# A change to a kernel

A Trainium2 kernel in Tile. Each change is traced through the code before it is run; then its result is given, and at the end why.

## The inputs

From the reference program:

~~~python
kernel_name = 'mk_adj_resnorm_d2_adj_512_afa544'
def setup_inputs(seed: int = 0):
    np.random.seed(seed)
    _w = jnp.asarray
    def _rec_inputs():
        import jax
        import jax.numpy as jnp
        _gk = jax.random.key(seed)
        x = -0.0002928 + 1 * jax.random.normal(jax.random.fold_in(_gk, 1), (64, 256, 512), jnp.float32)
        _a = jax.random.bernoulli(jax.random.fold_in(_gk, 2), 0.125, (256, 256))
        _af = _a.astype(jnp.float32)
        adj = _af
        return x, adj
    x, adj = _rec_inputs()
    def _L0_gnn_setup():
        import jax, jax.numpy as jnp
        import numpy as np
        B, N, D, H = (4, 2048, 512, 8)
        HD = D // H
        key = jax.random.key(seed)
        ks = jax.random.split(key, 10)
        x = jax.random.normal(ks[0], (B, N, D), dtype=jnp.float32)
        adj = (jax.random.uniform(ks[1], (N, N)) < 0.1).astype(jnp.float32)
        s = 1.0 / np.sqrt(D)
        Wq = jax.random.normal(ks[2], (D, D), dtype=jnp.float32) * s
        Wk = jax.random.normal(ks[3], (D, D), dtype=jnp.float32) * s
        Wv = jax.random.normal(ks[4], (D, D), dtype=jnp.float32) * s
        Wo = jax.random.normal(ks[5], (D, D), dtype=jnp.float32) * s
        bq = jnp.zeros((D,), jnp.float32)
        bk = jnp.zeros((D,), jnp.float32)
        bv = jnp.zeros((D,), jnp.float32)
        bo = jnp.zeros((D,), jnp.float32)
        return {'x': x, 'adj': adj, 'Wq': Wq, 'bq': bq, 'Wk': Wk, 'bk': bk, 'Wv': Wv, 'bv': bv, 'Wo': Wo, 'bo': bo}
    _L0_gnn_all = _L0_gnn_setup()
    _L0_gnn_in = {k: v for k, v in _L0_gnn_all.items() if k in ('Wq', 'bq', 'Wk', 'bk', 'Wv', 'bv', 'Wo', 'bo', )}
    del _L0_gnn_all
    def _L1_gnn_setup():
        import jax, jax.numpy as jnp
        import numpy as np
        B, N, D, O = (8, 4096, 512, 512)
        key = jax.random.key(seed)
        k1, k2, k3, k4 = jax.random.split(key, 4)
        x = jax.random.normal(k1, (B, N, D), dtype=jnp.float32)
        adj = jax.random.uniform(k2, (N, N), dtype=jnp.float32)
        weight = jax.random.normal(k3, (D, O), dtype=jnp.float32) * 0.02
        bias = jax.random.normal(k4, (O,), dtype=jnp.float32) * 0.02
        return {'x': x, 'adj': adj, 'weight': weight, 'bias': bias}
    _L1_gnn_all = _L1_gnn_setup()
    _L1_gnn_in = {k: v for k, v in _L1_gnn_all.items() if k in ('weight', 'bias', )}
    del _L1_gnn_all
    return {
        "x": x,
        "adj": adj,
        "L0_gnn_Wq": _L0_gnn_in["Wq"],
        "L0_gnn_bq": _L0_gnn_in["bq"],
        "L0_gnn_Wk": _L0_gnn_in["Wk"],
        "L0_gnn_bk": _L0_gnn_in["bk"],
        "L0_gnn_Wv": _L0_gnn_in["Wv"],
        "L0_gnn_bv": _L0_gnn_in["bv"],
        "L0_gnn_Wo": _L0_gnn_in["Wo"],
        "L0_gnn_bo": _L0_gnn_in["bo"],
        "L1_gnn_weight": _L1_gnn_in["weight"],
        "L1_gnn_bias": _L1_gnn_in["bias"],
    }
~~~

## The kernel

This version passes the check below. Parts that the changes do not touch are left out, as marked.

~~~python
import math
from contextlib import ExitStack
import concourse.bass as bass
import concourse.tile as tile
# ... lines 5 to 16 stand in the diff
    good = fast(tc, x, adj, wq, bq, wk, bk, wv, bv, wo, bo, w1, b1, out)
    with tc.If(good < P):
        general(tc, x, adj, wq, bq, wk, bk, wv, bv, wo, bo, w1, b1, out)
def fast(tc, x, adj, wq, bq, wk, bk, wv, bv, wo, bo, w1, b1, out):
    nc = tc.nc
    B, N, D = x.shape
    HD = D // H
    DC = D // P
    NC = N // P
    NP = B // 2
    HF = D // 2
    assert B % 2 == 0 and B > 2 and D == 512 and N == 256 and HD == 64
    qscale = 1.0 / math.sqrt(HD)
    xc = x.rearrange("(t b) (c p) d -> t b c p d", b=2, p=P)
    xb = x.rearrange("(t b) (m i) (d q j) -> t d q i (b m) j", b=2, i=32, d=DC, q=4)
    xr = x.rearrange("(t b) (c p) d -> t p b c d", b=2, p=P)
    outr = out.rearrange("(t b) (c p) d -> t b p c d", b=2, p=P)
    ctx = ExitStack()
# ... lines 35 to 57 stand in the diff
            nc.sync.dma_start(R[p], xr[p])
# ... lines 59 to 71 stand in the diff
                for a in range(2):
# ... lines 73 to 79 stand in the diff
        nc.vector.tensor_tensor(t2, b22, t1, op=OP.subtract)
        nc.vector.tensor_tensor(t3, b22, b12, op=OP.subtract)
        nc.vector.tensor_tensor(t4, b21, t2, op=OP.subtract)
    def by_partition(b, name):
        t = cpool.tile([P, DC], F32, name=name)
        nc.sync.dma_start(t, b.rearrange("(c p) -> p c", p=P))
        return t
    def on_all(b, name):
# ... lines 88 to 124 stand in the diff
        for n, blocks in enumerate(((t[:, 0], t[:, 1]), (b12, t[:, 2]))):
            for d in range(DC):
                nc.tensor.matmul(pm[:, n, :], wide[:, d, :], blocks[d // 2][:, d % 2, :], start=d == 0,
                                 stop=d == DC - 1)
        nc.vector.tensor_tensor(bo_s, bo_s, pm.rearrange("p n e -> p (n e)"), op=OP.add)
    due = []
    def later(n, f, *args):
        due.append([n, f, args])
    def tick():
        for d in due:
            d[0] -= 1
        ready = [d for d in due if d[0] <= 0]
        due[:] = [d for d in due if d[0] > 0]
        for _, f, args in ready:
            f(*args)
    SEVEN = [("a11", 0, 0, True), ("a12", 1, 1, True), ("s2", 4, 0, False), ("s3", 5, 1, True),
             ("s1", 3, 0, False), ("a22", 6, 1, False), ("s4", 2, 0, False)]
    flat = lambda t: t.rearrange("p k b i -> p k (b i)")
    def blocks(lo, hi, b=None):
        cut = flat if b is None else lambda t: t[:, :, b, :]
        return dict(a11=cut(lo[:, 0]), a21=cut(lo[:, 1]), a12=cut(hi[:, 0]), a22=cut(hi[:, 1]))
    def row_sums(rows, sums):
        a11, a21, a12, a22 = (rows[k] for k in ("a11", "a21", "a12", "a22"))
        s1, s2, s4 = (sums[:, i] for i in range(3))
        for i, args in enumerate(((s1, a21, a22, OP.add), (s2, s1, a11, OP.subtract), (a21, a11, a21, OP.subtract),
                                  (s4, a12, s2, OP.subtract))):
            later(i + 1, nc.vector.tensor_tensor, *args)
        rows.update(s1=s1, s2=s2, s3=a21, s4=s4)
        return rows
    def sums_of(name):
        return one.tile([P, 3, 2, HF], F32, name=name)
    BANKS = {}
    def block_product(key, i, rows, w, weight_first):
        name, t, bank, begins = SEVEN[i]
        if begins:
            BANKS[key, bank] = ps_mm.tile([P, 2, HF], F32, name="mm")
        pm = BANKS[key, bank]
        left, right = (w[:, t], rows[name]) if weight_first else (rows[name], w[:, t])
        for j in range(left.shape[-1] // P):
            for k in range(2):
                nc.tensor.matmul(pm[:, j, :], left[:, k, j * P:(j + 1) * P], right[:, k, :],
# ... lines 166 to 187 stand in the diff
        if i in (0, 2, 3, 6):
# ... lines 189 to 232 stand in the diff
        sm = SM[p, u] = one.tile([P, 2, 2, N], F32, name="sm")
        nc.vector.tensor_tensor(sm, E[p, u, 0], E[p, u, 1], op=OP.add)
    def values(p, u):
        g, b = UNITS[u]
        if (p, g) not in O:
            O[p, g] = four.tile([P, NC, 2, 2, P], F32, name="o")
        while (p, u) not in SM:
# ... lines 240 to 275 stand in the diff
        nc.vector.tensor_tensor(R[p][:, b], R[p][:, b], bias[:, None, :].to_broadcast([P, NC, D]), op=OP.add)
    def with_bo(p, b):
        biased(p, b, bo_s)
    def stats(p, layer, b, c):
        if (p, layer) not in ST:
            ST[p, layer] = small.tile([P, 4, nc.vector.BN_AGGR_DIM], F32, name="mv")
        st = small.tile([P, nc.vector.BN_STATS_DIM], F32, name="st")
        nc.vector.bn_stats(st, R[p][:, b, c, :])
        nc.vector.bn_aggr(ST[p, layer][:, 2 * b + c, :], st)
    def rstd_of(p, layer):
# ... lines 286 to 302 stand in the diff
    def onto_r(p, layer, i, rows, w):
# ... lines 304 to 425 stand in the diff
    good = one.tile([P, N // 32], F32, name="good")
    nc.vector.tensor_scalar(good, acc, RANGE, None, op0=OP.is_le)
    least = one.tile([P, 1], F32, name="least")
    nc.vector.tensor_reduce(least, good, AX.X, OP.min)
    count = ps_mm.tile([P, 1], F32, name="mm")
    nc.tensor.matmul(count[0:32], ones, least, start=True, stop=True)
    n_good = one.tile([1, 1], mybir.dt.int32, name="n_good")
    nc.vector.tensor_copy(n_good, count[0:1])
    got = nc.values_load(n_good[0:1, 0:1], min_val=0, max_val=P,
                         skip_runtime_bounds_check_because="it counts partitions")
    ctx.close()
    return got
def general(tc, x, adj, wq, bq, wk, bk, wv, bv, wo, bo, w1, b1, out):
    nc = tc.nc
    B, N, D = x.shape
    DC, NC, G, HG = D // P, N // P, 2, H // 2
    xr = x.rearrange("b (c p) d -> b p c d", p=P)
    outr = out.rearrange("b (c p) d -> b p c d", p=P)
    with ExitStack() as ctx:
        cpool = ctx.enter_context(tc.tile_pool(name="g_consts", bufs=1))
        work = ctx.enter_context(tc.tile_pool(name="g_work", bufs=1))
        small = ctx.enter_context(tc.tile_pool(name="g_small", bufs=2))
        ps_sc = ctx.enter_context(tc.tile_pool(name="g_sc", bufs=1, space=bass.MemoryType.PSUM))
        ps_mm = ctx.enter_context(tc.tile_pool(name="g_mm", bufs=2, space=bass.MemoryType.PSUM))
        ident = cpool.tile([P, P], F32, name="g_ident")
        make_identity(nc, ident)
        def weights(w, name):
            t = cpool.tile([P, DC, D], F32, name=name)
            nc.sync.dma_start(t, w.rearrange("(c p) e -> p c e", p=P))
            return t
        def on_all(b, name):
            t = cpool.tile([P, D], F32, name=name)
            nc.sync.dma_start(t, b.partition_broadcast(P))
            return t
        def by_partition(b, name):
            t = cpool.tile([P, DC], F32, name=name)
            nc.sync.dma_start(t, b.rearrange("(c p) -> p c", p=P))
            return t
        wq_s, wk_s, wv_s = weights(wq, "g_wq"), weights(wk, "g_wk"), weights(wv, "g_wv")
        wo_s, w1_s = weights(wo, "g_wo"), weights(w1, "g_w1")
        bq_s, bk_s = by_partition(bq, "g_bq"), by_partition(bk, "g_bk")
        bv_s, bo_s, b1_s = on_all(bv, "g_bv"), on_all(bo, "g_bo"), on_all(b1, "g_b1")
        adj_s = cpool.tile([P, NC, N], F32, name="g_adj")
        nc.sync.dma_start(adj_s, adj.rearrange("(c p) m -> p c m", p=P))
        mask = cpool.tile([P, NC, N], F32, name="g_mask")
        nc.vector.tensor_scalar(mask, adj_s, -1.0, 1.0, op0=OP.mult, op1=OP.add)
        nc.vector.tensor_scalar(mask, mask, MASKED, None, op0=OP.mult)
        adjT = cpool.tile([P, NC, N], F32, name="g_adjT")
        pt = ps_mm.tile([P, NC, N], F32, name="g_mm")
        for mc in range(NC):
            for c in range(NC):
                nc.tensor.transpose(pt[:, mc, c * P:(c + 1) * P], adj_s[:, c, mc * P:(mc + 1) * P], ident)
        nc.vector.tensor_copy(adjT, pt)
        power = cpool.tile([P, 1], F32, name="g_power")
        nc.gpsimd.memset(power, -0.5)
        def flipped(to, rows, c):
            pt = ps_mm.tile([P, DC, P], F32, name="g_mm")
            for d in range(DC):
                nc.tensor.transpose(pt[:, d, :], rows[:, c, d * P:(d + 1) * P], ident)
            nc.vector.tensor_copy(to[:, :, c * P:(c + 1) * P], pt)
        def product(left, right, n):
            pm = ps_mm.tile([P, n], F32, name="g_mm")
            for d in range(DC):
                nc.tensor.matmul(pm, left(d), right(d), start=d == 0, stop=d == DC - 1)
            return pm
        def layer_norm(y, res, pm):
            nc.vector.tensor_tensor(y, pm, res, op=OP.add)
            st = small.tile([P, nc.vector.BN_STATS_DIM], F32, name="g_st")
            nc.vector.bn_stats(st, y)
            mv = small.tile([P, nc.vector.BN_AGGR_DIM], F32, name="g_mv")
            nc.vector.bn_aggr(mv, st)
            ve = small.tile([P, 1], F32, name="g_ve")
            nc.vector.tensor_scalar(ve, mv[:, 1:2], EPS, None, op0=OP.add)
            rstd = small.tile([P, 1], F32, name="g_rstd")
            nc.gpsimd.tensor_tensor(rstd, ve, power, op=OP.pow)
            nc.vector.tensor_scalar(y, y, mv[:, 0:1], rstd, op0=OP.subtract, op1=OP.mult)
        with tc.For_i(0, B, 1) as i:
            X = work.tile([P, NC, D], F32, name="g_x")
            nc.sync.dma_start(X, xr[bass.ds(i, 1)].rearrange("o p c d -> p (o c) d"))
            XT = work.tile([P, DC, N], F32, name="g_xT")
            for c in range(NC):
                flipped(XT, X, c)
            QT = work.tile([P, DC, N], F32, name="g_qT")
            KT = work.tile([P, DC, N], F32, name="g_kT")
            for w, b, to in ((wq_s, bq_s, QT), (wk_s, bk_s, KT)):
                for c in range(DC):
                    pm = product(lambda d: w[:, d, c * P:(c + 1) * P], lambda d: XT[:, d, :], N)
                    nc.vector.tensor_scalar(to[:, c, :], pm, b[:, c:c + 1], None, op0=OP.add)
            nc.vector.tensor_scalar(QT, QT, 1.0 / math.sqrt(D // H), None, op0=OP.mult)
            V = work.tile([P, NC, D], F32, name="g_v")
            for c in range(NC):
                pm = product(lambda d: XT[:, d, c * P:(c + 1) * P], lambda d: wv_s[:, d, :], D)
                nc.vector.tensor_tensor(V[:, c, :], pm, bv_s, op=OP.add)
                nc.vector.tensor_tensor(X[:, c, :], X[:, c, :], bo_s, op=OP.add)
            O = work.tile([P, NC, D], F32, name="g_o")
            for c in range(NC):
                for g in range(G):
                    sc = ps_sc.tile([P, 2, HG // 2, N], F32, name="g_sc")
                    for a in range(HG // 2):
                        for s in range(2):
                            r = slice(s * 64, (s + 1) * 64)
                            nc.tensor.matmul(sc[:, s, a, :], QT[r, g * 2 + a, c * P:(c + 1) * P],
                                             KT[r, g * 2 + a, :], start=True, stop=True)
                    e = work.tile([P, HG, N], F32, name="g_e")
                    nc.vector.tensor_tensor(e, sc.rearrange("p s a n -> p (s a) n"),
                                            mask[:, c:c + 1, :].to_broadcast([P, HG, N]), op=OP.add)
                    top = small.tile([P, HG], F32, name="g_top")
                    nc.vector.tensor_reduce(top, e, AX.X, OP.max, negate=True)
                    total = small.tile([P, HG], F32, name="g_total")
                    for j in range(HG):
                        nc.scalar.activation(e[:, j, :], e[:, j, :], AF.Exp, bias=top[:, j:j + 1],
                                             accum_out=total[:, j:j + 1])
                    rs = small.tile([P, HG], F32, name="g_rs")
                    nc.vector.reciprocal(rs, total)
                    eT = work.tile([P, NC, HG, P], F32, name="g_eT")
                    for kc in range(NC):
                        pt = ps_mm.tile([P, HG, P], F32, name="g_mm")
                        for j in range(HG):
                            nc.tensor.transpose(pt[:, j, :], e[:, j, kc * P:(kc + 1) * P], ident)
                        nc.vector.tensor_copy(eT[:, kc], pt)
                    pv = ps_mm.tile([P, HG, 64], F32, name="g_mm")
                    for j in range(HG):
                        h = g * HG + 2 * (j % 2) + j // 2
                        for kc in range(NC):
                            nc.tensor.matmul(pv[:, j, :], eT[:, kc, j, :], V[:, kc, h * 64:(h + 1) * 64],
                                             start=kc == 0, stop=kc == NC - 1)
                    for j in range(HG):
                        h = g * HG + 2 * (j % 2) + j // 2
                        nc.vector.tensor_scalar(O[:, c, h * 64:(h + 1) * 64], pv[:, j, :], rs[:, j:j + 1], None,
                                                op0=OP.mult)
            for c in range(NC):
                flipped(XT, O, c)
            for c in range(NC):
                pm = product(lambda d: XT[:, d, c * P:(c + 1) * P], lambda d: wo_s[:, d, :], D)
                layer_norm(X[:, c, :], X[:, c, :], pm)
            for d in range(DC):
                pm = ps_mm.tile([P, N], F32, name="g_mm")
# ... lines 563 to 566 left out
            for c in range(NC):
                nc.vector.tensor_tensor(X[:, c, :], X[:, c, :], b1_s, op=OP.add)
                pm = product(lambda d: QT[:, d, c * P:(c + 1) * P], lambda d: w1_s[:, d, :], D)
# ... lines 570 to 574 left out
def kernel(**inputs):
# ... lines 576 to 581 left out
    arrays, args = {}, []
    for name in _INS:
        a = _np.ascontiguousarray(inputs[name])
        arrays[f"in_{name}_dram"] = a
        args.append(nc.dram_tensor(f"in_{name}_dram", a.shape, _mybir.dt.from_np(a.dtype), kind="ExternalInput").ap())
    for i, (shape, dtype) in enumerate(_OUTS):
        dt = _mybir.dt.from_np(_np.dtype(dtype))
        args.append(nc.dram_tensor(f"out_{i}_dram", shape, dt, kind="ExternalOutput").ap())
# ... lines 590 to 594 left out
~~~

## The check

Each version is built for the chip and then run in the instruction-level simulator with its race detector on. The run must end, and the outputs must be finite and agree with the reference within bounds. A version can fail by a data race, a semaphore race, a deadlock, NaN or inf, wrong values, a read of memory that it has not written, or a refusal by the build. The simulator fills memory that was never written with NaN and refuses most reads of bytes that still belong to an earlier tile. Tile gives a tile its slot at its first write; tiles of one tag take their slots in the order in which the code first writes them, while other ready work may be reordered; a deadlock over slots is found when the kernel is built.

## Change 1, to the kernel above

~~~diff
--- before.py
+++ after.py
@@ -5,12 +5,15 @@
 from concourse import mybir
 from concourse.masks import make_identity
 F32 = mybir.dt.float32
+F32R = mybir.dt.float32r
+I32 = mybir.dt.int32
 AF = mybir.ActivationFunctionType
 OP = mybir.AluOpType
 AX = mybir.AxisListType
 P = 128
 H = 8
 EPS = 1e-5
+FINE = 4096.0
 MASKED = -1000000000.0
 RANGE = 1e15
 def tile_adj_resnorm(tc, x, adj, wq, bq, wk, bk, wv, bv, wo, bo, w1, b1, out):
@@ -35,23 +38,23 @@
     pool = lambda name, bufs, **kw: ctx.enter_context(tc.tile_pool(name=name, bufs=bufs, **kw))
     cpool = pool("consts", 1)
     xpool = pool("xp", 1)
-    two = pool("two", 2)
+    stage = pool("stage", 4)
+    parts = pool("parts", 4)
+    wring = pool("wr", 5)
+    scratch = pool("scratch", 1, space=bass.MemoryType.DRAM)
     rpool = pool("rp", 2)
     one = pool("one", 1)
     qk = pool("qk", 3)
     four = pool("four", 4)
     small = pool("small", 2)
-    ps_at = pool("ps_at", 2, space=bass.MemoryType.PSUM)
+    ps_at = pool("ps_at", 4, space=bass.MemoryType.PSUM)
     ps_mm = pool("ps_mm", 4, space=bass.MemoryType.PSUM)
-    XC, R, XT, Q, K, V, E, SM, O, Y, ST = ({} for _ in range(11))
+    XC, R, XF, XG, XL, XD, Q, K, V, E, SM, O, HL, Y, ST = ({} for _ in range(15))
     def load_x(p, i):
         if p < NP:
-            t = XC[p, i] = xpool.tile([P, D], F32, name=f"x{i}")
-            if p == 0:
-                nc.sync.dma_start(t, xc[p, i % 2, i // 2])
-            else:
-                for q in range(4):
-                    nc.sync.dma_start(t[q * 32:(q + 1) * 32].rearrange("i (m j) -> i m j", j=32), xb[p, i, q])
+            t = XC[p, i] = stage.tile([P, D], F32, name="x")
+            for q in range(4):
+                nc.sync.dma_start(t[q * 32:(q + 1) * 32].rearrange("i (m j) -> i m j", j=32), xb[p, i, q])
     def load_r(p):
         if p < NP:
             R[p] = rpool.tile([P, 2, NC, D], F32, name="r")
@@ -59,13 +62,14 @@
     ones = cpool.tile([P, 32], F32, name="ones")
     nc.gpsimd.memset(ones, 1.0)
     for i in range(4):
-        load_x(0, i)
-    ident = cpool.tile([P, P], F32, name="ident")
+        t = XC[0, i] = four.tile([P, D], F32, name="v")
+        nc.sync.dma_start(t, xc[0, i // 2, i % 2])
+    ident = one.tile([P, P], F32, name="zc")
     make_identity(nc, ident)
     W, B12 = {}, {}
     def weights(name, w, b12, queue, by_head=False):
         t = W[name] = cpool.tile([P, 7, 2, HF], F32, name="w" + name)
-        b12 = B12[name] = one.tile([P, 2, HF], F32, name=b12)
+        b12 = B12[name] = one.tile([P, 2, 2, HF], F32, name=b12)[:, 0]
         for to, k, n in ((t[:, 0], 0, 0), (t[:, 1], 1, 0), (b12, 0, 1), (t[:, 2], 1, 1)):
             quarter = w[k * HF:(k + 1) * HF, n * HF:(n + 1) * HF]
             if by_head:
@@ -73,7 +77,7 @@
                     queue.dma_start(to[:, a], quarter.rearrange("(h a i) e -> a h i e", h=4, a=2)[a])
             else:
                 queue.dma_start(to, quarter.rearrange("(c p) e -> p c e", p=P))
-    def weight_sums(name, _):
+    def weight_sums(name):
         t, b12 = W[name], B12[name]
         b11, b21, b22, t1, t2, t3, t4 = (t[:, i] for i in range(7))
         nc.vector.tensor_tensor(t1, b12, b11, op=OP.subtract)
@@ -88,37 +92,70 @@
         t = cpool.tile([P, D], F32, name=name)
         nc.sync.dma_start(t, b.partition_broadcast(P))
         return t
-    weights("v", wv, "b12", nc.scalar)
+    STREAMED = dict(v=wv, q=wq, k=wk)
+    WP, SCRATCH = {}, {}
+    def load_w(name, p, i):
+        if p < NP:
+            t = wring.tile([P, DC, D], F32R, name="wr")
+            nc.gpsimd.dma_start(t, SCRATCH[name, i])
+            WP[name, p, i] = lambda k: t[:, k]
+    FIRST = {}
+    def first_weight(name, tiles, queue):
+        for k in range(DC):
+            FIRST[name, k] = tiles[k * len(tiles) // DC][:, k % (DC // len(tiles))]
+            SCRATCH[name, k] = scratch.tile([P, DC, D], F32, name=f"{name}{k}") if k < 3 else None
+        n = DC // len(tiles)
+        for i, t in enumerate(tiles):
+            queue.dma_start(t, STREAMED[name][i * n * P:(i + 1) * n * P].rearrange("(c p) e -> p c e", p=P))
+    def split_w(name, k):
+        high, low, diff = (parts.tile([P, D], F32R, name=n) for n in ("high", "low", "diff"))
+        split(FIRST[name, k], one.tile([P, D], F32, name="vc"), high, low, diff)
+        nc.scalar.activation(low, low.bitcast(F32), AF.Copy, scale=FINE)
+        nc.scalar.activation(diff, diff.bitcast(F32), AF.Copy, scale=-1 / FINE)
+        for i, part in enumerate((high, low, diff)):
+            nc.sync.dma_start(SCRATCH[name, i][:, k], part.bitcast(F32))
+    LOADS = [(1 + n // 4, n % 4) for n in range(4 * NP - 4)]
+    def load_next():
+        if LOADS:
+            load_x(*LOADS.pop(0))
+    def split(a, cut, high, low, diff):
+        nc.vector.tensor_scalar(cut.bitcast(I32), a.bitcast(I32), -int(FINE), None, op0=OP.bitwise_and)
+        nc.vector.tensor_tensor(low, a, cut, op=OP.subtract)
+        nc.scalar.activation(high, cut, AF.Copy)
+        nc.vector.scalar_tensor_tensor(diff, low.bitcast(F32), -(FINE + 1), a, op0=OP.mult, op1=OP.add)
+    first_weight("v", [four.tile([P, 2, D], F32, name="o") for _ in range(2)], nc.scalar)
     nc.scalar.activation(small.tile([P, 1], F32, name="table"), ones[:, 0:1], AF.Exp)
-    weights("q", wq, "e0", nc.sync)
+    whole = lambda: [rpool.tile([P, DC, D], F32, name="r")]
+    first_weight("q", whole(), nc.sync)
     bq_s, bk_s = by_partition(bq, "bq"), by_partition(bk, "bk")
-    weights("k", wk, "e1", nc.sync)
+    first_weight("k", whole(), nc.sync)
     adj_s = one.tile([P, NC, N], F32, name="sm")
     nc.sync.dma_start(adj_s, adj.rearrange("(c p) m -> p c m", p=P))
-    load_r(0)
-    load_r(1)
+    for _ in range(4):
+        load_next()
     bv_s = cpool.tile([P, DC], F32, name="bv")
     for d in range(DC):
         nc.sync.dma_start(bv_s[:, d:d + 1], bv.rearrange("(g h a i u) -> g a h i u", h=4, a=2, i=32, u=1)[d // 2, d % 2])
     bo_s, b1_s = on_all(bo, "bo"), on_all(b1, "b1")
     power = cpool.tile([P, 4], F32, name="power")
     nc.gpsimd.memset(power, -0.5)
-    adjT = cpool.tile([P, NC, N], F32, name="adjT")
+    adjT = cpool.tile([P, NC, N], F32R, name="adjT")
+    mask = adjT.bitcast(F32)
     acc = cpool.tile([P, N // 32], F32, name="acc")
-    def adj_t(*_):
+    def adj_t():
         pt = ps_mm.tile([P, NC, N], F32, name="mm")
         for mc in range(NC):
             for c in range(NC):
                 nc.tensor.transpose(pt[:, mc, c * P:(c + 1) * P], adj_s[:, c, mc * P:(mc + 1) * P], ident)
         nc.vector.tensor_copy(adjT, pt)
-        square = one.tile([P, NC, N], F32, name="z")
+        square = one.tile([P, NC, N], F32, name="vc")
         nc.vector.tensor_tensor(square, adj_s, adj_s, op=OP.mult)
         nc.vector.tensor_tensor(square, square, adj_s, op=OP.not_equal)
         nc.vector.memset(acc, 0.0)
         nc.vector.tensor_reduce(acc[:, 0:1], square, AX.XY, OP.max)
         nc.vector.tensor_scalar(acc, acc, RANGE * RANGE, None, op0=OP.mult)
-    def bv_wo(*_):
-        wide = one.tile([P, DC, P], F32, name="z")
+    def bv_wo():
+        wide = one.tile([P, DC, P], F32, name="vc")
         nc.vector.tensor_copy(wide, bv_s[:, :, None].to_broadcast([P, DC, P]))
         pm = ps_mm.tile([P, 2, HF], F32, name="mm")
         t, b12 = W["o"], B12["o"]
@@ -166,22 +203,36 @@
                                  start=begins and j == 0 and k == 0, stop=k == 1, skip_group_check=True)
         return pm
     def x_t(p, i):
-        if i == 0:
-            t = two.tile([P, NC, DC, 2, P], F32, name="xT")
-            XT[p] = dict(t=t, **blocks(t[:, :, 0:2], t[:, :, 2:4]))
-        t = XT[p]["t"]
         xs = XC.pop((p, i))
         if p == 0:
             pt = ps_mm.tile([P, DC, P], F32, name="mm")
+            if i == 0:
+                for d in range(DC):
+                    if d % 2 == 0:
+                        t = qk.tile([P, 2, D], F32, name="kT")
+                    XF[p, d] = t[:, d % 2]
             for d in range(DC):
                 nc.tensor.transpose(pt[:, d, :], xs[:, d * P:(d + 1) * P], ident)
-            nc.scalar.activation(t[:, i // 2, :, i % 2, :], pt, AF.Copy)
+            for d in range(DC):
+                to = XF[p, d][:, i * P:(i + 1) * P]
+                if d % 2:
+                    nc.scalar.activation(to, pt[:, d], AF.Copy)
+                else:
+                    nc.vector.tensor_copy(to, pt[:, d])
         else:
-            nc.vector.transpose(t[:, :, i].rearrange("p c b i -> p b c i"),
-                                xs.rearrange("p (b c i) -> p b c i", b=2, c=NC))
-        load_x(p + 1, i)
-    def x_sums(p, i):
-        row_sums(XT[p], sums_of("xs"))
+            if p > 1:
+                XF[p, i] = xpool.tile([P, D], F32, name="xT")
+                XC[p, i] = xs
+            elif i % 2 == 0:
+                t = four.tile([P, 2, D], F32, name="o")
+                XF[p, i], XF[p, i + 1] = t[:, 0], t[:, 1]
+            nc.vector.transpose(XF[p, i], xs)
+            if p == 1:
+                load_next()
+    def x_parts(p, k):
+        XG[p, k], XL[p, k], XD[p, k] = (parts.tile([P, D], F32R, name=n) for n in ("high", "low", "diff"))
+        split(XF.pop((p, k)), XC.pop((p, k)), XG[p, k], XL[p, k], XD[p, k])
+        load_next()
     def assembled(i, pm, out, first):
         half, chunk = ((0, 0), (0, 0), (0, 1), (1, 1), (1, 1), (0, 1), (1, 0))[i]
         to = out(half, chunk)
@@ -189,44 +240,57 @@
             first(to, pm, half)
         else:
             nc.vector.tensor_tensor(to, to, pm, op=OP.add)
-    def q_or_k(p, i, is_k):
-        T, b = (K, bk_s) if is_k else (Q, bq_s)
-        pm = block_product("qk"[is_k], i, XT[p], W["qk"[is_k]], True)
-        def out(g, c):
-            if (p, g) not in T:
-                T[p, g] = qk.tile([P, NC, 2, 2, P], F32, name="kT" if is_k else "qT")
-            return T[p, g][:, c].rearrange("p a b i -> p a (b i)")
-        def first(to, pm, g):
-            for a in range(2):
-                nc.scalar.activation(to[:, a], pm[:, a], AF.Identity, bias=b[:, 2 * g + a:2 * g + a + 1])
-        assembled(i, pm, out, first)
-    def v_rows(p, i):
-        pm = block_product("v", i, XT[p], W["v"], False)
-        def out(g, c):
-            if (p, g) not in V:
-                V[p, g] = four.tile([P, NC, 2, HF], F32, name="v")
-            return V[p, g][:, c]
-        assembled(i, pm, out, lambda to, pm, g: nc.scalar.activation(to, pm, AF.Copy))
-    def q_cols(p, i):
-        q_or_k(p, i, False)
-    def k_cols(p, i):
-        q_or_k(p, i, True)
+    def part_products(name, p, j, rows_first):
+        near = ps_mm.tile([P, D], F32, name="mm")
+        if p < 2:
+            for k in range(DC):
+                left, right = (XF[p, k], FIRST[name, k]) if rows_first else (FIRST[name, k], XF[p, k])
+                nc.tensor.matmul(near, left[:, j * P:(j + 1) * P], right, start=k == 0, stop=k == DC - 1)
+            return near, None
+        far = ps_mm.tile([P, D], F32, name="mm")
+        for i, (xs, to) in enumerate(((XG, near), (XL, near), (XD, far))):
+            for k in range(DC):
+                a, b = xs[p, k], WP[name, p, i](k)
+                left, right = (a, b) if rows_first else (b, a)
+                nc.tensor.matmul(to, left[:, j * P:(j + 1) * P], right, start=k == 0 and i != 1,
+                                 stop=k == DC - 1 and i != 0)
+        return near, far
+    def joined(to, near, far, **kw):
+        nc.scalar.activation(to, near, AF.Identity, scale=1 + 1 / FINE if far else 1.0, **kw)
+        if far:
+            nc.vector.tensor_tensor(to, to, far, op=OP.add)
+    def q_or_k(p, j, is_k):
+        T, b, name = (K, bk_s, "k") if is_k else (Q, bq_s, "q")
+        g, a = divmod(j, 2)
+        if a == 0:
+            T[p, g] = qk.tile([P, 2, 2, N], F32, name=name + "T")
+        joined(T[p, g][:, a].rearrange("p b i -> p (b i)"), *part_products(name, p, j, False), bias=b[:, j:j + 1])
+    def v_rows(p, j):
+        b, c = divmod(j, 2)
+        if c == 0:
+            V[p, b] = four.tile([P, NC, D], F32, name="v")
+        joined(V[p, b][:, c], *part_products("v", p, j, True))
+    def q_cols(p, j):
+        q_or_k(p, j, False)
+    def k_cols(p, j):
+        q_or_k(p, j, True)
     UNITS = [(g, b) for g in range(2) for b in range(2)]
     def scores(p, u):
         g, b = UNITS[u]
         for kc in range(NC):
-            sc = ps_at.tile([P, 2, 2, N], F32, name="at")
+            sc = [ps_at.tile([P, 2, N], F32, name="at") for s in range(2)]
             for a in range(2):
                 for s in range(2):
                     r = slice(s * HD, (s + 1) * HD)
-                    nc.tensor.matmul(sc[:, s, a, :], K[p, g][r, kc, a, b, :], Q[p, g][r, :, a, b, :],
+                    nc.tensor.matmul(sc[s][:, a, :], K[p, g][r, a, b, kc * P:(kc + 1) * P], Q[p, g][r, a, b, :],
                                      start=True, stop=True)
             e = E[p, u, kc] = one.tile([P, 2, 2, N], F32, name=f"e{kc}")
-            nc.scalar.activation(e, sc, AF.Exp, scale=qscale)
+            for s in range(2):
+                nc.scalar.activation(e[:, s], sc[s], AF.Exp, scale=qscale)
             later(1 + kc, masked, p, u, kc)
     def masked(p, u, kc):
         e = E[p, u, kc].rearrange("p s a n -> p (s a) n")
-        nc.vector.tensor_tensor(e, e, adjT[:, kc:kc + 1, :].to_broadcast([P, 4, N]), op=OP.mult)
+        nc.vector.tensor_tensor(e, e, mask[:, kc:kc + 1, :].to_broadcast([P, 4, N]), op=OP.mult)
         if kc:
             later(1, summed, p, u)
     def summed(p, u):
@@ -240,36 +304,39 @@
             tick()
         e = [E.pop((p, u, kc)) for kc in range(NC)]
         sm = SM.pop((p, u))
-        at = ps_at.tile([P, 2, 2, N], F32, name="at")
+        at = ps_at.tile([P, 2, N], F32, name="at")
+        for h in range(4):
+            nc.tensor.matmul(at[h * 32:(h + 1) * 32, 0, :], ones, sm[:, h % 2, h // 2, :], start=True, stop=True)
+        zc = one.tile([P, N], F32, name="zc")
+        nc.scalar.activation(zc, at[:, 0, :], AF.Copy)
+        at = ps_at.tile([P, 2, N], F32, name="at")
         for a in range(2):
             for kc in range(NC):
                 for h in range(4):
-                    col = h * HD + a * 32
-                    nc.tensor.matmul(at[h * 32:(h + 1) * 32, 0, a, :], V[p, g][:, kc, b, col:col + 32],
+                    col = g * HF + h * HD + a * 32
+                    nc.tensor.matmul(at[h * 32:(h + 1) * 32, a, :], V[p, b][:, kc, col:col + 32],
                                      e[kc][:, h % 2, h // 2, :], start=kc == 0, stop=kc == NC - 1)
-        for h in range(4):
-            nc.tensor.matmul(at[h * 32:(h + 1) * 32, 1, 0, :], ones, sm[:, h % 2, h // 2, :], start=True, stop=True)
-        later(1, divided, p, u, at)
-    def divided(p, u, at):
+        vc = one.tile([P, 2, N], F32, name="vc")
+        nc.scalar.activation(vc, at, AF.Copy)
+        later(1, divided, p, u, vc, zc)
+    def divided(p, u, vc, zc):
         g, b = UNITS[u]
         z = one.tile([P, N], F32, name="z")
-        nc.vector.transpose(z, at[:, 1, 0, :])
+        nc.vector.transpose(z, zc)
         z1 = z.rearrange("p (j k) -> p j k", k=32)[:, :, 0]
         rz = small.tile([P, N // 32], F32, name="rz")
         nc.vector.reciprocal(rz, z1)
-        rs = one.tile([P, N], F32, name="rs")
+        rs = one.tile([P, N], F32, name="zc")
         nc.vector.transpose(rs, rz[:, :, None].to_broadcast([P, N // 32, 32]))
         nc.vector.tensor_tensor(O[p, g][:, :, :, b, :].rearrange("p c a i -> p a c i"),
-                                at[:, 0].rearrange("p a (c i) -> p a c i", c=NC),
+                                vc.rearrange("p a (c i) -> p a c i", c=NC),
                                 rs.rearrange("p (c i) -> p c i", c=NC)[:, None].to_broadcast([P, 2, NC, P]), op=OP.mult)
         seen = small.tile([P, N // 32], F32, name="seen")
         nc.gpsimd.tensor_tensor(seen, rz, z1, op=OP.add)
         nc.gpsimd.tensor_tensor(acc, acc, seen, op=OP.add)
-        if p == NP - 1:
-            if u == 0:
-                PART[0] = sums_of("xs")
+        if p >= NP - 2:
             if g == 1:
-                PART[0, b] = row_sums(blocks(O[p, 0], O[p, 1], b), PART[0][:, :, :, b * P:(b + 1) * P])
+                by_batch(p, 0, b, O[p, 0], O[p, 1])
         elif u == 3:
             O[p] = row_sums(blocks(O.pop((p, 0)), O.pop((p, 1))), sums_of("ys"))
     def biased(p, b, bias):
@@ -286,17 +353,22 @@
         mv = ST[p, layer]
         ve = small.tile([P, 4], F32, name="ve")
         nc.vector.tensor_scalar(ve, mv[:, :, 1], EPS, None, op0=OP.add)
-        rstd = ST[p, layer, "r"] = small.tile([P, 4], F32, name="rstd")
+        ST[p, layer, "r"] = rstd, less = [small.tile([P, 4], F32, name=n) for n in ("rstd", "less")]
         nc.gpsimd.tensor_tensor(rstd, ve, power, op=OP.pow)
+        nc.vector.scalar_tensor_tensor(less, mv[:, :, 0], -1.0, rstd, op0=OP.mult, op1=OP.mult)
     def normed(p, layer):
-        mv, rstd = ST.pop((p, layer)), ST.pop((p, layer, "r"))
+        rstd, less = ST.pop((p, layer, "r"))
+        ST.pop((p, layer))
         for b in range(2):
             for c in range(NC):
                 i = 2 * b + c
-                nc.vector.tensor_scalar(R[p][:, b, c, :], R[p][:, b, c, :], mv[:, i, 0:1], rstd[:, i:i + 1],
-                                        op0=OP.subtract, op1=OP.mult)
+                nc.scalar.activation(R[p][:, b, c, :], R[p][:, b, c, :], AF.Identity, scale=rstd[:, i:i + 1],
+                                     bias=less[:, i:i + 1])
             if layer:
                 nc.sync.dma_start(outr[p, b], R[p][:, b])
+            elif b == 0:
+                for half in range(2):
+                    halves(p, b, half)
         if layer:
             R.pop(p)
             load_r(p + 2)
@@ -304,122 +376,166 @@
         pm = block_product("r", i, rows, w, False)
         out = lambda half, c: R[p][:, :, c, half * HF:(half + 1) * HF]
         assembled(i, pm, out, lambda to, pm, half: nc.vector.tensor_tensor(to, to, pm, op=OP.add))
-        at = later if p == NP - 2 and layer else lambda n, f, *args: f(*args)
         if i >= 5:
             for b in range(2):
-                at(10, stats, p, layer, b, 6 - i)
+                stats(p, layer, b, 6 - i)
         if i == 6:
-            at(10, rstd_of, p, layer)
-            later(11 if p == NP - 2 and layer else 1, normed, p, layer)
+            rstd_of(p, layer)
+            later(1, normed, p, layer)
     def o_proj(p, i):
         while p not in O:
             tick()
         onto_r(p, 0, i, O[p], W["o"])
+    def halves(p, b, half):
+        if half == 0:
+            hl = one.tile([P, 2, NC, HF], F32R, name="hl")
+        elif p < NP - 2:
+            hl = one.tile([P, 3, NC, HF], F32R, name="ys")
+        else:
+            hl = qk.tile([P, 2, NC, HF], F32R, name=("qT", "kT")[b])
+        HL[p, b, half] = hl
+        r = R[p][:, b, :, half * HF:(half + 1) * HF]
+        nc.scalar.activation(hl[:, 0], r, AF.Copy)
+        nc.vector.tensor_tensor(hl[:, 1], r, hl[:, 0].bitcast(F32), op=OP.subtract)
     def adj_x(p, i):
         b, half = divmod(i, 2)
         if b == 0:
-            Y[p, half] = four.tile([P, NC, 2, 2, P], F32, name="o")
+            Y[p, half] = four.tile([P, NC, 2, 2, P], F32, name="v" if p == NP - 2 else "o")
+        while (p, b, half) not in HL:
+            tick()
+        hl = HL.pop((p, b, half))
         pm = ps_mm.tile([P, 2, N], F32, name="mm")
         for j in range(2):
-            d = half * 2 + j
             for mc in range(NC):
-                nc.tensor.matmul(pm[:, j, :], R[p][:, b, mc, d * P:(d + 1) * P], adjT[:, mc, :],
-                                 start=mc == 0, stop=mc == NC - 1)
+                for i in range(2):
+                    nc.tensor.matmul(pm[:, j, :], hl[:, i, mc, j * P:(j + 1) * P], adjT[:, mc, :],
+                                     start=mc == 0 and i == 0, stop=mc == NC - 1 and i == 1)
         nc.scalar.activation(Y[p, half][:, :, :, b, :].rearrange("p c j i -> p j c i"), pm.rearrange("p j (c i) -> p j c i", c=NC), AF.Copy)
         if half:
             later(1, biased, p, b, b1_s)
-        if p == NP - 1:
-            if i == 1:
-                PART[1] = sums_of("ys")
+        if p < NP - 2 and b == 0:
+            later(1, halves, p, 1, half)
+        if p >= NP - 2:
             if half:
-                PART[1, b] = row_sums(blocks(Y[p, 0], Y[p, 1], b), PART[1][:, :, :, b * P:(b + 1) * P])
-        elif i == 3:
+                by_batch(p, 1, b, Y[p, 0], Y[p, 1])
+        elif b and half:
             Y[p] = row_sums(blocks(Y.pop((p, 0)), Y.pop((p, 1))), sums_of("ys"))
     def last(p, i):
         onto_r(p, 1, i, Y[p], W["1"])
     PART = {}
-    def part(layer, b, i):
-        p = NP - 1
-        while (layer, b) not in PART:
+    def by_batch(p, layer, b, lo, hi):
+        if b == 0:
+            if (p, layer) == (NP - 1, 0):
+                PART[p, layer] = sums_of("ys")
+            else:
+                t = wring.tile([P, DC, D], F32, name="wr")
+                PART[p, layer] = t[:, 0:3].rearrange("p s (k e) -> p s k e", k=2)
+        PART[p, layer, b] = row_sums(blocks(lo, hi, b), PART[p, layer][:, :, :, b * P:(b + 1) * P])
+    def part(p, layer, b, i):
+        while (p, layer, b) not in PART:
             tick()
-        pm = block_product(("r", b), i, PART[layer, b], W["o1"[layer]], False)
+        pm = block_product(("r", b), i, PART[p, layer, b], W["o1"[layer]], False)
         out = lambda half, c: R[p][:, b:b + 1, c, half * HF:(half + 1) * HF]
         add = lambda to, pm, half: nc.vector.tensor_tensor(to, to, pm, op=OP.add)
         assembled(i, pm[:, 0:1], out, add)
         if i >= 5:
             c = 6 - i
-            r = R[p][:, b, c]
             st = small.tile([P, nc.vector.BN_STATS_DIM], F32, name="st")
-            nc.vector.bn_stats(st, r)
+            nc.vector.bn_stats(st, R[p][:, b, c])
             mv = small.tile([P, nc.vector.BN_AGGR_DIM], F32, name="mv1")
             nc.vector.bn_aggr(mv, st)
             ve = small.tile([P, 1], F32, name="ve1")
             nc.vector.tensor_scalar(ve, mv[:, 1:2], EPS, None, op0=OP.add)
             rstd = small.tile([P, 1], F32, name="rstd1")
             nc.gpsimd.tensor_tensor(rstd, ve, power[:, 0:1], op=OP.pow)
-            later(1, finished, layer, b, c, mv, rstd)
-    def finished(layer, b, c, mv, rstd):
-        r = R[NP - 1][:, b, c]
-        nc.vector.tensor_scalar(r, r, mv[:, 0:1], rstd, op0=OP.subtract, op1=OP.mult)
+            less = small.tile([P, 1], F32, name="less1")
+            nc.vector.scalar_tensor_tensor(less, mv[:, 0:1], -1.0, rstd, op0=OP.mult, op1=OP.mult)
+            later(1, finished, p, layer, b, c, rstd, less)
+    def finished(p, layer, b, c, rstd, less):
+        r = R[p][:, b, c]
+        nc.scalar.activation(r, r, AF.Identity, scale=rstd, bias=less)
         if layer:
-            nc.sync.dma_start(outr[NP - 1, b, :, c], r)
+            nc.sync.dma_start(outr[p, b, :, c], r)
+        elif c == 0:
+            for half in range(2):
+                halves(p, b, half)
     def last_window():
-        w = NP - 1
-        s, a = ([lambda u=u, f=f: f(w, u) for u in (0, 2, 1, 3)] for f in (scores, values))
-        o, y, l = ([lambda i=i, f=f: f(w - 1, i) for i in range(n)] for f, n in ((o_proj, 7), (adj_x, 4), (last, 7)))
-        bo_b = [lambda b=b: with_bo(w, b) for b in range(2)]
-        po, pl = ([[lambda b=b, i=i, layer=layer: part(layer, b, i) for i in range(7)] for b in range(2)] for layer in range(2))
-        py = [[lambda b=b, i=i: adj_x(w, 2 * b + i) for i in range(2)] for b in range(2)]
+        p, q = NP - 2, NP - 1
+        chain = lambda p, layer, b: [(part, p, layer, b, i) for i in range(7)]
+        y = lambda p, b: [(adj_x, p, 2 * b), (adj_x, p, 2 * b + 1)]
         mixed = lambda m, n: [f for pair in zip(m, n) for f in pair]
-        for f in (s[0:1] + o[0:4] + bo_b + a[0:1] + s[1:2] + o[4:7] + a[1:2] + s[2:3] + y[0:2] + a[2:3] + s[3:4] + y[2:] +
-                  l[0:2] + a[3:4] + mixed(l[2:], po[0][:5]) + mixed(po[1][:2], po[0][5:]) + po[1][2:] + py[0] +
-                  pl[0][:2] + mixed(py[1], pl[0][2:4]) + mixed(pl[1][:3], pl[0][4:]) + pl[1][3:]):
-            f()
+        seq = [(values, p, 3), (scores, q, 0)] + y(p, 0)
+        m, n = chain(p, 1, 0), chain(p, 0, 1)
+        seq += mixed(m[:2], n[:2]) + [(with_bo, q, 0), (values, q, 0), (scores, q, 2)] + mixed(m[2:], n[2:])
+        seq += [(with_bo, q, 1), (values, q, 2), (scores, q, 1)] + y(p, 1)
+        m, n = chain(p, 1, 1), chain(q, 0, 0)
+        seq += mixed(m[:2], n[:2]) + m[2:3] + [(values, q, 1), (scores, q, 3)]
+        seq += n[2:3] + m[3:4] + n[3:5] + m[4:5] + n[5:] + m[5:] + [(values, q, 3)] + y(q, 0)
+        m, n = chain(q, 1, 0), chain(q, 0, 1)
+        seq += n[:2] + m[:1] + n[2:4] + m[1:2] + n[4:] + m[2:5]
+        seq += mixed(y(q, 1), m[5:]) + chain(q, 1, 1)
+        for f, *args in seq:
+            f(*args)
             tick()
         while due:
             tick()
     def between(w):
         pre = [w + 1] if w + 1 < NP else []
         post = [w - 1] if w >= 1 else []
-        a = lambda f, n, t: [(t, f, p, i) for p in pre for i in range(n)]
-        z = lambda f, n, t: [(t, f, p, i) for p in post for i in range(n)]
-        both = lambda m, n: [s for pair in zip(m, n) for s in pair] if m and n else m + n
-        o, v, q, k = z(o_proj, 7, 1.72), a(v_rows, 7, 1.72), a(q_cols, 7, 1.72), a(k_cols, 7, 1.72)
-        bo_steps = [(0.0, with_bo, w, b) for b in range(2) if 0 <= w < NP]
-        x_steps = [(0.0, x_t, w + 2, i) for i in range(4) if w + 2 < NP]
-        wk = both(z(last, 7, 1.72), k)
+        a = lambda f, n: [(f, p, i) for p in pre for i in range(n)]
+        z = lambda f, n: [(f, p, i) for p in post for i in range(n)]
+        o, l, y = z(o_proj, 7), z(last, 7), z(adj_x, 4)
+        v, q, k = a(v_rows, 4), a(q_cols, 4), a(k_cols, 4)
+        bo_steps = [(with_bo, w, b) for b in range(2) if 0 <= w < NP]
+        x_steps = [(x_t, w + 2, i) for i in range(4) if w + 2 < NP]
+        x_parts_ = [(x_parts, w + 2, i) for i in range(4) if w + 2 < NP]
+        x_all = [s for pair in zip(x_steps, x_parts_) for s in pair]
+        load = lambda *what: [(load_w, n, w + 1 + d, i) for n, d, i in what]
+        slot = [None]
         if w == -1:
-            return [(0.45, x_t, 0, 0), (0.45, x_t, 0, 1), (0.0, weight_sums, "v", 0)] + v[:2] + \
-                [(0.45, x_t, 0, 2), (0.45, x_t, 0, 3), (0.0, x_sums, 0, 0)] + q[:2] + v[2:4] + \
-                [(0.0, weight_sums, "q", 0)] + v[4:] + q[2:4] + [(0.0, weight_sums, "k", 0)] + q[4:] + \
-                [(0.45, adj_t, 0, 0)] + k[:2] + x_steps[:2] + k[2:4] + x_steps[2:] + k[4:]
+            seq = [(x_t, 0, i) for i in range(4)]
+            split_v, split_q = ([(split_w, n, i) for i in range(4)] for n in "vq")
+            for i in range(4):
+                seq += v[i:i + 1] + split_v[i:i + 1]
+            for i in range(4):
+                seq += q[i:i + 1] + split_q[i:i + 1]
+            seq += [(adj_t,)]
+            for i in range(4):
+                seq += k[i:i + 1] + x_steps[i:i + 1]
+            return seq + load(("v", 2, 0), ("v", 2, 1), ("v", 2, 2), ("q", 2, 0), ("q", 2, 1))
         if w == 0:
-            weights("1", w1, "b12", nc.sync)
-            v[4:4] = [(0.0, weight_sums, "1", 0)]
-            q[:0] = [(0.0, lambda *_: weights("o", wo, "b12", nc.sync, True), 0, 0)]
-            q[4:4] = [(0.86, bv_wo, 0, 0), (0.0, weight_sums, "o", 0)]
-        return a(x_sums, 1, 0.0) + both(o, v) + q[:3] + z(adj_x, 4, 1.72) + q[3:5] + bo_steps + q[5:] + \
-            wk[:2] + x_steps[:2] + wk[2:4] + x_steps[2:] + wk[4:]
+            weights("1", w1, "hl", nc.sync)
+            split_k = [(split_w, "k", i) for i in range(4)]
+            return slot + v + [(weight_sums, "1"), (weights, "o", wo, "hl", nc.sync, True)] + slot + q[:3] + split_k + \
+                slot + q[3:] + k[:1] + [(bv_wo,), (weight_sums, "o"), (load_r, 0)] + k[1:2] + slot + k[2:] + bo_steps + \
+                x_all + [(load_r, 1)]
+        v += load(("q", 0, 2), ("k", 0, 0), ("k", 0, 1))
+        q += load(("k", 0, 2), ("v", 1, 0), ("v", 1, 1))
+        after_k = load(("v", 1, 2), ("q", 1, 0), ("q", 1, 1)) + x_all if w + 2 < NP else []
+        seq = slot + v[:2] + o[:1] + v[2:3] + o[1:2] + v[3:] + o[2:3] + slot + o[3:4] + q[:1] + o[4:5] + q[1:2] + \
+            o[5:] + q[2:] + slot + y[:2] + k[:1] + y[2:] + k[1:2] + bo_steps[:1] + l[:1] + k[2:3] + bo_steps[1:] + \
+            l[1:2] + k[3:] + after_k
+        if w < NP - 2:
+            return seq + slot + l[2:]
+        o0 = [(part, w, 0, 0, i) for i in range(7)]
+        return seq + l[2:3] + slot + l[3:4] + o0[:1] + l[4:5] + o0[1:3] + l[5:6] + o0[3:5] + l[6:] + o0[5:]
     def window(w):
-        steps = between(w)
-        slots = [(f, w, u) for u in range(4) for f in (scores, values)] if 0 <= w < NP else []
-        whole, done, n = sum(s[0] for s in steps), 0.0, len(slots)
-        while steps or slots:
-            if slots and done >= whole * (n - len(slots)) / n - 1e-6:
-                f, p, u = slots.pop(0)
-                f(p, u)
-            elif steps:
-                t, f, p, i = steps.pop(0)
-                f(p, i)
-                done += t
-                tick()
+        units = [(w - 1, 3)] + [(w, u) for u in range(4)]
+        for step in between(w):
+            if step is None:
+                before = units.pop(0)
+                if before[0] >= 0:
+                    values(*before)
+                scores(*units[0])
             else:
-                f, p, u = slots.pop(0)
-                f(p, u)
-                tick()
+                f, *args = step
+                f(*args)
+            tick()
     with tc.manual_schedule(engines={mybir.EngineType.PE, mybir.EngineType.DVE}):
         window(-1)
-    for w in range(NP - 1):
+    with tc.manual_schedule(engines={mybir.EngineType.PE}):
+        window(0)
+    for w in range(1, NP - 1):
         window(w)
     with tc.manual_schedule(engines={mybir.EngineType.PE}):
         last_window()
~~~

### Trace

1. The hunks in order.
 - Constants: `F32R`, `I32` and `FINE` are added.
 - Pools: `two` goes; `stage` 4, `parts` 4, `wring` 5 and a DRAM `scratch` come. `ps_at` becomes 4 tiles.
 - Start: batch pair 0 loads into tag `v`, the identity takes tag `zc`, and `b12` takes tag `hl`.
 - Weights: `first_weight`, `split_w`, `load_w`, `split`. First weights borrow tags `o` and `r`.
 - `adjT` becomes F32R. Tag `vc` serves as scratch.
 - `x_t`, `x_parts` and `part_products` replace the seven-product form for Q, K and V.
 - Scores use one tile per `s`. `values` copies PSUM to `zc` and `vc`.
 - `normed` moves to ScalarE. `halves` splits R for `adj_x`.
 - `by_batch`/`part` now cover the last two pairs, and the windows are rewritten.

2. SBUF total, bytes per partition.
 - consts: two weights 28672, bo and b1 4096, adjT 2048, ones 128, five small tiles 160, so 35104.
 - xT 2048, stage 8192, parts 12*2048 = 24576, wr 5*8192 = 40960, r 16384.
 - one: zc 1024, hl 4096, vc 2048, sm 4096, e0 and e1 8192, z 1024, ys 6144, three small 96, so 26720.
 - qk 6*4096 = 24576, four 8*4096 = 32768, small 12 tags*2*32 = 768.
 - The sum is 212096. The Trainium skill's SBUF page gives 224 minus 16 KiB, about 208 KiB. It fits by about 700 bytes.

3. PSUM: `ps_at.tile([P, 2, N]` is 2048 bytes, one bank, times 4; `mm` is at most 2048 bytes, times 4. That is eight banks exactly. Can the two row tiles (`r` at 0 and at 64) meet in one bank? `sc[s]` is a separate tile per row tile, so no.

4. Algebra of the split. With x = h+l and w = H+L, `near` = hH + 4096lL and `far` = -(h-4096l)(H-4096L)/4096 = -hH/4096 + hL + lH - 4096lL. `scale=1 + 1 / FINE` adds hH/4096 + lL. The total is hH+hL+lH+lL, which is right. `diff` is a - 4097l = h - 4096l, as needed. In `split_w` the in-place scaling of `low` comes after the `diff` read of it. Rounding of `far` is weighted by 1/4096, so it stays small. Flags: `near` starts at i=0,k=0 and stops at i=1,k=3; `far` starts and stops within i=2.

5. Operands. `high` is written by ScalarE as F32R, `low` and `diff` by VectorE as F32R, `adjT` by `tensor_copy`, and the ring by a `nc.gpsimd.dma_start` from F32 DRAM. That last is a cast, which the Trainium skill's DMA page allows only from GpSimd, and GpSimd issues it. Stores to scratch use `part.bitcast(F32)`, with no cast on SP. The AND runs on I32 views of both sides. Pairs 0 and 1 use F32 on both matmul sides.

6. Layout. For p>=1 the tile holds partition q*32+i, column (b m) j; block transposition gives feature q*32+j at column b*256+m*32+i. For p=0, `xc[p, i // 2, i % 2]` goes to columns i*128, the same order. K and Q as `[P,2,2,N]` are read as `[r, a, b, ...]`, and head h=2a+s matches `h % 2, h // 2`. V is now full width and `col = g*HF + h*HD + a*32` selects it.

7. Tag `kT` in window -1: XF takes two tiles, K[0,0] the third and K[0,1] the fourth of three. K[0,1] is first written at j=2, while j=3 still reads XF. Is that a cycle? The j=3 matmuls need only a free `mm` bank and do not wait on the j=2 activation. PE order places no dependent work between them; `x_t(1, 2)` is a VectorE transpose into tag `o`. The activation waits, the matmuls finish, and the slot frees. No cycle.

8. Tag `qT`: in window 0, `q[:3]` includes j=2, which creates Q[1,1], the fourth tile. Q[0,0] is last read by scores(0,1), in the second slot, issued before `q[:3]`. Closed.

9. Weight ring of 5. Window -1 loads v0,v1,v2,q0,q1 for p=2, after `split_v` and `split_q`. Window 1: after v come q2,k0,k1 (v's three slots free); after q come k2 and v0,v1 of p=3; after k come v2,q0,q1. Never more than five are live. k's scratch is written in window 0. At w=NP-2, p=NP is skipped by `if p < NP`, and the `PART` tiles start after k.

10. Tags `r`, `v`, `o`. R[0] needs q's first weight, whose last read is q j=3 in window 0; `load_r(0)` follows `q[3:]`. R[1] follows `k[2:]`. V[0,*] reuse the x tiles after all four `x_t`. `o`: v's two tiles are last read by v(1), before values(0,0). Y[NP-2] goes to `v` while V[NP-1] holds two, so four in all, since values(NP-2,3) precedes `y(p, 0)`. O of the last two pairs fills `o` with four; Y[NP-1] comes after chain(p,0,1) is complete.

11. One-buffer tags. `zc`: the identity's last read is `adj_t`, in window -1. In `divided`, `rs` follows the transpose that last reads `zc`. `vc` is read by the multiply in the same tick, before the next `values`. `ys`: O sums are read through o[6], then HL[p,0,1], then HL[p,1,1] queued after adj_x(p,1), then Y sums after adj_x(p,3) read HL[p,1,1]. `hl` follows adj_x(p,0) alike. In the last two pairs half 1 goes to `qT`/`kT`, where at most two are live. `hl` first holds b12 of "1", finished by `weight_sums`, then b12 of "o".

12. Delayed sums. At NP-2 the fourth slot's tick runs `divided(u=2)`; the next ticks issue s1 (after l[3]), s2 (after o0[0]), s3 (after l[4]), s4 (after o0[1]). o0[2] reads s2, and o0[3] reads s3. In the last window, y(p,0)'s second tick queues, s1 comes after m[0] at the latest, s2 after n[0], s3 after m[1], before m[2] and m[3]. In chain(q,1,1), m[6] and two products stand before i=2. Closed.

13. PSUM chains. Key `("r", b)` always differs between interleaved chains: b=0 with b=1 in all three mixes. Bank 0 of each stays open from i=0 to 6, and two short banks remain. Beside one open `last` bank 0, `part_products` needs two, which leaves room. Slots come from a free pool, so a long-lived bank is not forced.

14. R updates. `halves(p,1,...)` precedes `biased(p,1)`. `finished` for c=1 (i=5) runs before c=0 (i=6) triggers `halves`. `adj_x` shadows `i`, but later code uses only `b` and `half`. `normed` gives r*rstd - mean*rstd, which is right.

15. Slots per window: four `None` in window 0 and in each later one, the last at the tail of `seq`; this matches the five-entry `units`. The last window visits units 0,2,1,3, each with `values` before the next `scores`, so `e0`/`e1` are consumed first.

16. Weighing. No fault was found. The riskiest access is the K[0,1] write over XF while j=3 reads it, closed because those matmuls do not depend on that write. The remaining risks are the SBUF margin of about 700 bytes and F32R accuracy. The forecast is a pass.

Verdict before the run: it passes the check (chance of passing: 77 in 100).

### Result

The version passed the check. It also gave the right result on a Trainium2 chip.

## Why change 1 passed

A near version deadlocked:

~~~text
DeadlockException: Deadlock detected!
Tile o_408 (needed by I-410, InstStreamTranspose from kernel.py::229) is waiting for a slot of tag 'o' (without tag= or offset=, a tile's tag is its name) of pool 'four' (bufs=4); all of that tag's slots are held by o_108, o_109, o_381, o_382.
Tile wr_1009 (needed by I-1010, InstDMACopy from kernel.py::100) is waiting for a slot of tag 'wr' (without tag= or offset=, a tile's tag is its name) of pool 'wr' (bufs=5); all of that tag's slots are held by wr_428, wr_430, wr_432, wr_434, wr_436.
[cut]
~~~

From that version to this one:

~~~diff
--- before.py
+++ after.py
@@ -224,7 +224,7 @@
                 XF[p, i] = xpool.tile([P, D], F32, name="xT")
                 XC[p, i] = xs
-            else:
-                if i % 2 == 0:
-                    XF[p, i], XF[p, i + 1] = (four.tile([P, 2, D], F32, name="o")[:, j] for j in range(2))
+            elif i % 2 == 0:
+                t = four.tile([P, 2, D], F32, name="o")
+                XF[p, i], XF[p, i + 1] = t[:, 0], t[:, 1]
             nc.vector.transpose(XF[p, i], xs)
             if p == 1:
~~~

The tightest place is tag `o` of pool `four`, with four slots. `first_weight("v", ...)` takes two for the V weights, which `part_products` still reads as `FIRST[name, k]` for pair 1 in window 0. The `x_t(1, i)` calls at the end of window -1 must therefore fit in the other two.

`t = four.tile([P, 2, D], F32, name="o")` makes one tile at i=0 and one at i=2, and `t[:, 0], t[:, 1]` serve two chunks each. Two plus two is four.

The near version called `four.tile` inside the generator, once per `j`, so each even i made two tiles and used half of each. The weights and the i=0 pair filled all four slots. The message shows this: `o_408`, needed by a transpose, waits while `o_108`, `o_109`, `o_381` and `o_382` hold the tag. Those slots free only after pair 1's products, and these need the blocked transpose's output. The deciding rule comes from the message: a tag has only `bufs` slots, and a new tile waits for one to be released. The `wr_1009` wait is likely a consequence, because its ring tiles are read by later products.

Once pair 1's V products are done, the two weight slots serve `O[0, 0]` and `O[0, 1]`.

The trace in hindsight. The forecast was right. Steps 7 to 11 on slots carried it, but the deciding count is missing: step 7 names the transpose "into tag `o`", and step 10 counts only "v's two tiles", never the two for `XF[1, i]` beside them.

Step 11, "at most two live": `qT` holds three, two of Q[NP-1] and one half. Step 12, "s2 after n[0], s3 after m[1]": `by_batch` runs inside `adj_x`, so s1 comes in that call's tick, s2 after m[0], s3 after n[0]. Step 15, "the last at the tail of `seq`": in window 0 it stands before `k[2:]`, and at NP-2 before `l[3:4]`.

The recounted 212096 bytes stands. The result settles the doubts over the SBUF margin of about 700 bytes and F32R accuracy.

To carry over. When a change lets staging data borrow a tag that other tiles still hold, count every call of `tile()` on that tag, those inside a generator included, against its `bufs` up to the last read of the earlier holders.
